# A change to a kernel

A Trainium2 kernel in raw Bass for eight cores. Each change is traced through the code before it is run; then its result is given, and at the end why.

## The inputs

From the reference program:

~~~python
kernel_name = 'mk_macaron_d1_jaxref_2048_7c9bac'
def setup_inputs(seed: int = 0):
    np.random.seed(seed)
    _w = jnp.asarray
    def _L0_attn_setup():
        import jax, jax.numpy as jnp
        import numpy as np
        import math
        EMBED_DIM = 2048
        NUM_HEADS = 32
        GROUPS = 4
        HEAD_DIM = EMBED_DIM // NUM_HEADS
        HPG = NUM_HEADS // GROUPS
        key = jax.random.key(seed)
        k_x, k_wq, k_bq, k_wkv, k_bkv = jax.random.split(key, 5)
        B, L = (4, 4096)
        scale = 1.0 / math.sqrt(EMBED_DIM)
        return {'x': jax.random.normal(k_x, (B, L, EMBED_DIM), dtype=jnp.float32), 'Wq': jax.random.normal(k_wq, (EMBED_DIM, EMBED_DIM), dtype=jnp.float32) * scale, 'bq': jax.random.normal(k_bq, (EMBED_DIM,), dtype=jnp.float32) * 0.01, 'Wkv': jax.random.normal(k_wkv, (EMBED_DIM, 2 * HEAD_DIM * GROUPS), dtype=jnp.float32) * scale, 'bkv': jax.random.normal(k_bkv, (2 * HEAD_DIM * GROUPS,), dtype=jnp.float32) * 0.01}
    _L0_attn_in = _L0_attn_setup()
    def _L0_ffn_setup():
        import jax, jax.numpy as jnp
        import numpy as np
        ZERO_POINT = 128.0
        def _dequant(wq, scale):
            return (wq.astype(jnp.float32) - ZERO_POINT) * scale[:, None]
        key = jax.random.key(seed)
        ks = jax.random.split(key, 7)
        H, I = (2048, 8192)
        B, S = (2, 2048)
        hidden_state = jax.random.normal(ks[0], (B, S, H), dtype=jnp.float32)
        gate_w = jax.random.randint(ks[1], (I, H), 0, 256, dtype=jnp.int32)
        up_w = jax.random.randint(ks[2], (I, H), 0, 256, dtype=jnp.int32)
        down_w = jax.random.randint(ks[3], (H, I), 0, 256, dtype=jnp.int32)
        gate_scale = jax.random.uniform(ks[4], (I,), dtype=jnp.float32) * 0.02
        up_scale = jax.random.uniform(ks[5], (I,), dtype=jnp.float32) * 0.02
        down_scale = jax.random.uniform(ks[6], (H,), dtype=jnp.float32) * 0.02
        return {'hidden_state': hidden_state, 'gate_w': gate_w, 'gate_scale': gate_scale, 'up_w': up_w, 'up_scale': up_scale, 'down_w': down_w, 'down_scale': down_scale}
    _L0_ffn_in = _L0_ffn_setup()
    _d = {
        "L0_attn_x": _L0_attn_in["x"],
        "L0_attn_Wq": _L0_attn_in["Wq"],
        "L0_attn_bq": _L0_attn_in["bq"],
        "L0_attn_Wkv": _L0_attn_in["Wkv"],
        "L0_attn_bkv": _L0_attn_in["bkv"],
        "L0_ffn_gate_w": _L0_ffn_in["gate_w"],
        "L0_ffn_gate_scale": _L0_ffn_in["gate_scale"],
        "L0_ffn_up_w": _L0_ffn_in["up_w"],
        "L0_ffn_up_scale": _L0_ffn_in["up_scale"],
        "L0_ffn_down_w": _L0_ffn_in["down_w"],
        "L0_ffn_down_scale": _L0_ffn_in["down_scale"],
    }
    _x0 = _d["L0_attn_x"]
    _d["L0_attn_x"] = jax.random.normal(jax.random.fold_in(jax.random.key(seed), 1), (1, 16384, 2048), dtype=_x0.dtype)
    del _x0
    return _d
~~~

## The kernel

This version passes the check below. Parts that the changes do not touch are left out, as marked.

~~~python
import contextlib
import numpy as np
import concourse.bass as bass
import concourse.mybir as mybir
from concourse.bass_utils import run_bass_kernel_spmd
F32 = mybir.dt.float32
BF16 = mybir.dt.bfloat16
F16 = mybir.dt.float16
I32 = mybir.dt.int32
AF = mybir.ActivationFunctionType
ALU = mybir.AluOpType
N_CORES = 8
T, D, I, G, HD = 2048, 2048, 8192, 4, 64
TT = 1024
HT = TT // 2
KB = D // 128
NCK = 4
IB = I // 128 // NCK
NP = IB // 2
SLAB = 16 * 128
CST = 3 * NP
NS = NCK * CST
SETW = 7 * 1024
NR = 4
GH = D // HD
EPS = 1e-5
GU_PROD = ((0, 0, 0, True), (1, 5, 4, True), (2, 4, 3, True), (0, 1, 1, False),
           (3, 2, 5, True), (2, 6, 2, False), (3, 3, 6, False))
DN_PROD = ((1, 5, 0, True), (0, 4, 1, True), (2, 6, 4, True), (1, 3, 3, False),
# ... lines 30 to 36 stand in the diff
    [("kv", g) for g in range(4)] + [("q", b) for b in range(10)] + [("ln", 0), ("ln", 1)]
    + [("q", b) for b in range(10, 16)],
)
ATT_FROM = (0, 2, 4, 5, 7, 8, 10, 12, 13, 15, 16)
A_ATT = {4 + i: range(ATT_FROM[i], ATT_FROM[i + 1]) for i in range(10)}
A_P1 = ({p: range(4 * p, 4 * p + 4) for p in range(8)},
        {p: range(2 * r.start, 2 * r.stop) for p, r in A_ATT.items()})
A_P2 = ({p: range(4 * p - 52, 4 * p - 48) for p in range(13, 21)},
        {16: range(0, 4), 17: range(4, 8), 18: range(8, 12), 19: range(12, 16), 20: range(16, 24), 21: range(24, 32)})
C_GS, C_US, C_DS, C_BQ, C_BKV, C_IND = 0, 64, 128, 144, 160, 164
C_N = C_IND + 16 * GH
C_ONE, C_DS2 = C_N, C_N + 128
CON_N = C_DS2 + 16
def set_number(f, c, w):
    return f * NS + c * CST + w
def from_ints(s):
    return s < NS
def kept(s):
    return s < NS
INT_ORDER = {s: n for n, s in enumerate(s for s in range(2 * NS) if from_ints(s))}
LOADS, INT_LOADS, STORES = {}, {}, {}
for _s in range(4 * NS):
# ... lines 59 to 61 left out
    STORES[_s] = 16 * sum(kept(z) for z in _same)
def sums_done(s):
    c, w = divmod(s, CST)
    if w < 2 * NP:
        return 64 * c + 3 * (w + 1), 32 * c + w + 1
    return 64 * c + 48 + 2 * (w - 2 * NP + 1), 32 * c + 16 + 2 * (w - 2 * NP + 1)
# ... lines 68 to 72 left out
def for_ffn(n):
    return n in (0, 1, 4, 5)
def unit(n, half, u):
    if half == 0 and in_ffn(n):
        return u % 16, u // 16
    if half == 1 and for_ffn(n):
# ... lines 79 to 94 left out
def host_prep(x, Wq, bq, Wkv, bkv, gw, gs, uw, us, dw, ds):
    x = np.asarray(x, dtype=np.float32).reshape(N_CORES, 2, TT, KB, 128)
    xt = np.ascontiguousarray(x.transpose(0, 1, 3, 4, 2))
    wint = np.empty((NCK, CST, 128, 2, 16, 128), dtype=np.int32)
    for m, W in enumerate((gw, uw)):
        s = slab_layout(np.asarray(W)).reshape(NCK, 2, NP, 128, 16, 128)
        wint[:, m:2 * NP:2] = s.transpose(0, 2, 3, 1, 4, 5)
    s = slab_layout(np.asarray(dw)).reshape(2, NP, 128, NCK, 16, 128)
    wint[:, 2 * NP:] = s.transpose(3, 1, 2, 0, 4, 5)
# ... lines 104 to 116 left out
    shared = dict(wint=wint.reshape(NS, 128, 2 * SLAB),
# ... lines 118 to 120 left out
def build_program():
    nc = bass.Bass("TRN2", target_bir_lowering=False)
    d_x = nc.dram_tensor("x", [2, KB, 128, TT], F32, kind="ExternalInput").ap()
    d_wint = nc.dram_tensor("wint", [NS, 128, 2 * SLAB], I32, kind="ExternalInput").ap()
    d_watt = nc.dram_tensor("watt", [20, 128, SLAB], F32, kind="ExternalInput").ap()
    d_con = nc.dram_tensor("con", [128, C_N], F32, kind="ExternalInput").ap()
    d_xo = nc.dram_tensor("xo", [2, KB, 128, TT], F32, kind="ExternalOutput").ap()
    d_wb = nc.dram_tensor("wb", [NS, 128, 2 * SLAB], BF16, kind="Internal").ap()
    d_y = nc.dram_tensor("y", [4, 128, 8 * HT], BF16, kind="Internal").ap()
    d_at = nc.dram_tensor("at", [2, GH, TT], F32, kind="Internal").ap()
    with contextlib.ExitStack() as stack:
        e = stack.enter_context
        Z = e(nc.sbuf_tensor("Z", [128, 112 * HT], BF16))
        WS = e(nc.sbuf_tensor("WS", [128, 3 * SETW], BF16))
        STG = e(nc.sbuf_tensor("STG", [128, 3 * 1024], F32))
        SG = e(nc.sbuf_tensor("SG", [128, 7 * HT], F32))
        RES = e(nc.sbuf_tensor("RES", [128, NR * TT], F32))
        MR = e(nc.sbuf_tensor("MR", [128, 2 * TT], F32))
        CON = e(nc.sbuf_tensor("CON", [128, CON_N], F32))
        PS = e(nc.psum_tensor("PS", [128, 4096], F32))
        zb, ws, stg, sg, res, mr, con, ps = (X[:] for X in (Z, WS, STG, SG, RES, MR, CON, PS))
        zh = Z[:].bitcast(F16)
        zf = Z[:].bitcast(F32)
        wh = WS[:].bitcast(F16)
        stg_b = STG[:].bitcast(BF16)
        stg_h = STG[:].bitcast(F16)
# ... lines 147 to 153 stand in the diff
                     "lx0 lx1 lx2 lx3 yst0 yst1 yst2 yst3 yld ls1 lsq ls2 lps lmn lms lst lve lsd lrs lxc lny yct "
                     "akv adk apr psc as8 ad0 aex arc aat ats abl0 abl1 amu aou").split():
            sem[name] = e(nc.semaphore(name))
        def yc(q, k):
            o = (q * 8 + k) * HT
            return zh[:, o:o + HT]
        def ya(n, k, t):
            o = (0 if n == 2 else 56 * HT) + k * TT + t * HT
            return zb[:, o:o + HT]
        def hc(q, j):
            o = 56 * HT + (j * 7 + q) * HT
            return zb[:, o:o + HT]
        def kk_ap(g):
            o = 48 * 256 + g * TT if g < 2 else 88 * 256 + (g - 2) * TT
            return zf[:, o:o + TT]
        def vv_ap(a, g):
            o = (32 if a == 0 else 96) * 256 + g * TT
            return zf[:, o:o + TT]
        def x0_ap(k, t):
            if k < 14:
                o = 56 * 256 + k * TT + t * HT
                return zf[:, o:o + HT]
            o = (k - 14) * TT + t * HT
            return res[:, o:o + HT]
        def sg_ap(i):
            return sg[:, i * HT:(i + 1) * HT]
        s1, g11, up_u, up_v, ga_u, ga_v, ga_c = (sg_ap(i) for i in range(7))
        att = sg[:, 4 * HT:6 * HT]
        def sq_ap(n, i):
            return stg[:, 2 * TT + i * HT:2 * TT + (i + 1) * HT]
        def x_ap(n, half, u):
            if n == 0:
                return x0_ap(*unit(n, half, u))
            if (n, half) == (4, 0):
                return res_ap(128 + u // 2, u % 2, u % 2 + 1)
# ... lines 189 to 194 stand in the diff
        def y_mem(n, u):
            k, t = unit(n, 1, u)
            if for_ffn(n):
                return d_y[((0, 3), (1, 2))[k // 8][t]][:, (k % 8) * HT:(k % 8 + 1) * HT]
            o = (k % 4) * TT + t * HT
            return d_y[k // 4][:, o:o + HT]
        def mean(t):
            return mr[:, t * HT:(t + 1) * HT]
        def rstd(t):
            return mr[:, TT + t * HT:TT + (t + 1) * HT]
        def wq_ap(s, i, view):
            o = (s % 3) * SETW + i * 1024
            return view[:, o:o + 1024]
        def view_of(s):
            return wh if s % CST < 2 * NP else ws
        def raw_ap(s):
            o = (s % 3) * SETW
            return ws[:, o:o + 2 * SLAB]
# ... lines 213 to 217 left out
        def pair(p):
            return ps[:, p * TT:(p + 1) * TT]
        def out_q(f, c, p, which):
            return (0, 64, 160, 224)[f] + 16 * c + 2 * p + which
        def res_ap(q, t0, t1):
            o = (q % NR) * TT
            return res[:, o + t0 * HT:o + t1 * HT]
        def gac_done(q):
            return 16 * (q // NR + 1)
        def gac_wait_all(E, count):
            for r in range(NR):
                E.wait_ge(sem[f"gac{r}"], 16 * ((count - r + NR - 1) // NR))
        with nc.Block() as block:
            @block.sync
            def _(sync):
                def x_load(n, half, u):
                    k, t = unit(n, half, u)
                    r = x_ring(n)
                    if u >= r:
                        if half == 0:
                            sync.wait_ge(sem["ls1"], 32 * n + u - r + 1)
                            sync.wait_ge(sem["lsq"], 32 * n + u - r + 1)
                        else:
# ... lines 241 to 246 stand in the diff
                    if half == 0 and u == 0:
                        if n == 2:
                            gac_wait_all(sync, 64)
                        if n == 3:
                            gac_wait_all(sync, 128)
                            sync.wait_ge(sem["hup"], 4 * 64)
                        if n == 5:
                            gac_wait_all(sync, 160)
                            sync.wait_ge(sem["aou"], 32)
                    if n == 4 and u == 0:
                        gac_wait_all(sync, 144)
                    src = d_x if n == 1 else d_xo
                    sync.dma_start(out=x_ap(n, half, u), in_=src[LN_TILE[n], k][:, t * HT:(t + 1) * HT]).then_inc(
                        sem[f"lx{u % r}"], 16)
                def y_store(n, u):
                    sync.wait_ge(sem["lny"], 32 * n + u + 1)
                    mem = y_mem(n, u)
                    src = stg_b[:, 4 * TT + (u % 4) * HT:4 * TT + (u % 4 + 1) * HT]
                    sync.dma_start(out=mem, in_=src).then_inc(sem[f"yst{u % 4}"], 16)
                def y_loads(n, f):
                    for r in range(4):
                        sync.wait_ge(sem[f"yst{r}"], 128 * (Y_ORDER[n] + 1))
                    sync.wait_ge(sem["pmd"], 7 * set_number(f, 3, 2 * NP))
                    for q in range(4):
                        o = ((0, 1, 2, 5)[q] if for_ffn(n) else q) * 8 * HT
                        sync.dma_start(out=zb[:, o:o + 8 * HT], in_=d_y[q]).then_inc(sem["yld"], 16)
                def xa_load(b):
                    q = 128 + b
                    sync.wait_ge(sem[f"gac{q % NR}"], gac_done(q - NR))
                    if b >= NR:
# ... lines 277 to 285 stand in the diff
                    else:
                        sync.wait_ge(sem["pmd"], 7 * (s - 2))
                    if s < 3 * NS:
                        k = s % NS if kept(s % NS) else NS + s % NS
                        sync.wait_ge(sem[f"wst{k % 3}"], STORES[k])
                    sync.dma_start(out=raw_ap(s), in_=d_wb[s % NS]).then_inc(sem[f"wld{s % 3}"], 16)
                def weights(s):
# ... lines 293 to 300 stand in the diff
                        sync.dma_start(out=d_at[a], in_=ab[0:GH, TT:2 * TT]).then_inc(sem["ats"], 16)
                        sync.wait_ge(sem["ats"], 16 * (a + 1))
                    if b >= 2:
                        sync.wait_ge(sem["aou"], 16 * a + b - 1)
                    o = (b % 2) * TT
                    for h in range(2):
                        row = d_at[a, 2 * b + h:2 * b + h + 1].broadcast_to([64, TT])
                        sync.dma_start(out=ab[64 * h:64 * h + 64, o:o + TT], in_=row).then_inc(
                            sem[f"abl{b % 2}"], 16)
                sync.dma_start(out=con[:, 0:C_N], in_=d_con).then_inc(sem["cld"], 16)
# ... lines 311 to 317 stand in the diff
                        for p in range(22):
                            for u in A_P1[0].get(p, ()):
                                x_load(3, 0, u)
                            for u in A_P2[0].get(p, ()):
                                x_load(3, 1, u)
                        for b in range(NR):
                            xa_load(b)
                        spread(0, 0)
                        spread(0, 1)
                        for b in range(2, 16):
                            spread(0, b)
                            if b + 2 < 16:
                                xa_load(b + 2)
                        for u in range(16):
                            x_load(4, 1, u)
                        load(2 * NS)
                        for u in range(16, 20):
                            x_load(4, 1, u)
                        load(2 * NS + 1)
                        for u in range(20, 32):
                            x_load(4, 1, u)
# ... lines 339 to 357 stand in the diff
                                if w == 17:
                                    y_loads(n, f)
                gac_wait_all(sync, 288)
            @block.tensor
            def _(tensor):
                def products(s, base, table, moving, before):
                    view = view_of(s)
                    for i, (b, wq, mv, opens) in enumerate(table):
                        w = wq_ap(s, wq, view)
                        for k in range(8):
                            before(i, k)
                            mm = tensor.matmul(bank(base + b), w[:, k * 128:(k + 1) * 128], moving(mv, k),
# ... lines 370 to 372 left out
                def gate_up(f, c, j, m):
# ... lines 374 to 376 left out
                    n = F_PHASE[f]
                    first = c == 0 and j == 0 and m == 0
                    def banks_free():
# ... lines 380 to 387 left out
                        elif P > 0:
                            d = P - 2 + m
                            tensor.wait_ge(sem["dne"], 6 * (d + 1))
                            tensor.wait_ge(sem["dna"], 4 * d + 2)
# ... lines 392 to 395 left out
                    def before(i, k):
                        if i == 0:
# ... lines 398 to 402 left out
                            if first and n not in Y_ORDER:
                                tensor.wait_ge(sem["lny"], 32 * n + 4 * k + 1)
# ... lines 405 to 418 left out
                def down(f, c, p):
                    s = set_number(f, c, 2 * NP + p)
                    d = 32 * f + 8 * c + p
                    last = 32 * f + 8 * c + 7
                    def before(i, k):
                        if k == 0 and i == 0:
                            tensor.wait_ge(sem["wcs"], sums_done(s)[0])
                            if p >= 2:
                                tensor.wait_ge(sem["dne"], 6 * (d - 1))
                                tensor.wait_ge(sem["dna"], 4 * (d - 2) + 2)
# ... lines 429 to 454 left out
                def feed_forward(f):
                    for c in range(NCK):
                        for j in range(NP):
                            gate_up(f, c, j, 0)
                            gate_up(f, c, j, 1)
                        for p in range(NP):
                            down(f, c, p)
                        if f < 3 and c in (1, 2):
                            d = 32 * f + 8 * c + 7
                            tensor.wait_ge(sem["dne"], 6 * d + 4)
                            tensor.wait_ge(sem["dna"], 4 * d + 2)
                            ln_half(F_PHASE[f] + 1, c - 1, 4)
# ... lines 467 to 473 left out
                def score(a, b):
# ... lines 475 to 477 left out
                    o = (b % 2) * TT
# ... lines 479 to 484 left out
                def attention(a):
# ... lines 486 to 488 left out
                    else:
                        tensor.wait_ge(sem["lny"], 32 * (n + 1))
                    if a == 0:
                        tensor.wait_ge(sem["dne"], 6 * 64)
                        tensor.wait_ge(sem["dna"], 4 * 64)
# ... lines 494 to 514 left out
                tensor.wait_ge(sem["cld"], 16)
                tensor.wait_ge(sem["cds"], 2)
                ln_half(0, 0, 4)
                ln_half(0, 1, 6)
                feed_forward(0)
                feed_forward(1)
                attention(0)
                attention(1)
                feed_forward(2)
                feed_forward(3)
            @block.scalar
            def _(scalar):
                def convert(s, quarters):
                    for r in quarters:
                        scalar.wait_ge(sem[f"wli{s % 3}"], INT_LOADS[s])
                        scalar.activation(out=wq_ap(s, r, view_of(s)), in_=wq_ap(s, r, view_of(s)),
                                          func=AF.Copy, bias=-128.0).then_inc(sem["cvt"], 1)
# ... lines 532 to 540 stand in the diff
                        scalar.wait_ge(sem[f"x0{k // 2}"], 32)
                    elif n == 4:
                        scalar.wait_ge(sem["aou"], k + 1)
                    else:
                        scalar.wait_ge(sem[f"lx{u % x_ring(n)}"], X_LOADS[n, 0, u])
                    if u == 0 and n in (2, 3, 5):
                        for r in range(4):
                            scalar.wait_ge(sem[f"yst{r}"], 128 * (1 if n == 2 else 2))
                    if k == 0:
                        if n > 0:
                            scalar.wait_ge(sem["lny"], 32 * n)
                        dst = rstd(t)
                    else:
                        if u >= 2:
                            scalar.wait_ge(sem["ls2"], 32 * n + u - 1)
                        dst = sq_ap(n, u % 2)
                    scalar.activation(out=dst, in_=x_ap(n, 0, u), func=AF.Square).then_inc(sem["lsq"], 1)
# ... lines 558 to 563 left out
                def gate(f, c, j):
# ... lines 565 to 568 left out
                    if stats:
                        mean_of(F_PHASE[f] + 1, c - 2, 4)
                    if j > 0:
                        scalar.wait_ge(sem["hup"], 4 * (P - 1) + 3)
                    elif f == 2 and c == 0:
                        scalar.wait_ge(sem["psc"], 32)
                    elif P > 0:
                        scalar.wait_ge(sem["dne"], 6 * (P - 1) + 1)
                    scalar.wait_ge(sem["pmd"], 7 * s + 1)
                    scalar.activation(out=s1, in_=bank(0), func=AF.Copy).then_inc(sem["s1c"], 1)
                    convert_rest(s)
                    if stats:
                        deviation(F_PHASE[f] + 1, c - 2)
                    scalar.wait_ge(sem["pmd"], 7 * s + 4)
                    if P > 0:
                        scalar.wait_ge(sem["hup"], 4 * (P - 1) + 1)
# ... lines 585 to 590 stand in the diff
                    scalar.activation(out=ga_c, in_=ga_c, func=AF.Silu, scale=lo).then_inc(sem["gsl"], 1)
                    scalar.wait_ge(sem["ued"], 5 * g + 5)
                    scalar.activation(out=ga_u, in_=ga_u, func=AF.Silu, scale=hi).then_inc(sem["gsl"], 1)
                    convert_first(s)
                def up(f, c, j):
                    s = set_number(f, c, 2 * j + 1)
                    g = 2 * (32 * f + 8 * c + j) + 1
                    scalar.wait_ge(sem["ued"], 5 * (g - 1) + 1)
# ... lines 599 to 604 stand in the diff
                    d = 32 * f + 8 * c + p
                    b0 = 4 * (p % 2)
                    if p == 0:
                        scalar.wait_ge(sem["hup"], 4 * d + 32)
                    else:
                        scalar.wait_ge(sem["dne"], 6 * (d - 1) + 1)
# ... lines 611 to 619 stand in the diff
                    scalar.wait_ge(sem["dne"], 6 * d + 3)
                    scalar.activation(out=res_ap(q1, 0, 1), in_=bank(b0 + 1), func=AF.Copy, scale=hi).then_inc(
                        sem["dna"], 1)
                    scalar.wait_ge(sem["dne"], 6 * d + 4)
                    scalar.activation(out=res_ap(q0, 1, 2), in_=bank(b0), func=AF.Copy, scale=lo).then_inc(
                        sem["dna"], 1)
                    scalar.wait_ge(sem["dne"], 6 * d + 5)
                    scalar.activation(out=res_ap(q1, 1, 2), in_=res_ap(q1, 1, 2), func=AF.Copy, scale=hi).then_inc(
                        sem["dna"], 1)
                    scalar.wait_ge(sem["dne"], 6 * d + 6)
                    scalar.activation(out=res_ap(q0, 0, 1), in_=res_ap(q0, 0, 1), func=AF.Copy, scale=lo).then_inc(
                        sem["dna"], 1)
                    convert_first(s)
                def scores(a):
# ... lines 634 to 636 left out
                    else:
                        scalar.wait_ge(sem["lny"], 32 * 3)
                    scalar.activation(out=ab[0:GH, 0:TT], in_=ps[0:GH, 3072:4096], func=AF.Copy,
                                      scale=1.0 / 8.0).then_inc(sem["as8"], 1)
                def exponential(a):
                    scalar.wait_ge(sem["ad0"], a + 1)
                    scalar.activation(out=ab[0:GH, 0:TT], in_=ab[0:GH, TT:2 * TT], func=AF.Exp).then_inc(
                        sem["aex"], 1)
                scalar.wait_ge(sem["cld"], 16)
                scalar.activation(out=con[:, C_DS2:C_DS2 + 16], in_=con[:, C_DS:C_DS + 16], func=AF.Copy,
                                  scale=0.5).then_inc(sem["cds"], 1)
                for u in range(32):
                    square(0, u)
                    if u % 4 == 3 and u >= 15:
                        convert(0, ((2, 3, 0, 1, None)[(u - 15) // 4],) if u < 31 else ())
                mean_of(0, 0, 4)
# ... lines 653 to 658 stand in the diff
                        for a in range(2):
                            for pos, (what, m) in enumerate(A_POS[a]):
                                if a == 1 and pos == 1:
                                    exponential(0)
                                if what == "kv":
                                    scalar.wait_ge(sem["wfa"], 20 * a + m + 1)
                                    if a == 1:
                                        scalar.wait_ge(sem["apr"], 16)
                                    for p0, dst in ((0, kk_ap(m)), (64, vv_ap(a, m))):
                                        scalar.activation(
                                            out=dst[p0:p0 + 64], in_=pair(pos % 3)[p0:p0 + 64],
                                            func=AF.Identity,
# ... lines 671 to 677 left out
                                for u in A_P1[a].get(pos, ()):
                                    square(3 + a, u)
# ... lines 680 to 683 left out
                    for c in range(NCK):
                        for j in range(NP):
# ... lines 686 to 689 left out
                        for p in range(NP):
                            down(f, c, p)
            @block.vector
            def _(vector):
                def sums(n, u):
                    k, t = unit(n, 0, u)
                    x = x_ap(n, 0, u)
                    if n == 0:
                        vector.wait_ge(sem[f"x0{k // 2}"], 32)
                    elif n == 4:
                        vector.wait_ge(sem["aou"], k + 1)
                    else:
                        vector.wait_ge(sem[f"lx{u % x_ring(n)}"], X_LOADS[n, 0, u])
                    if k == 0:
                        if n > 0:
                            vector.wait_ge(sem["lxc"], 32 * n)
                        vector.tensor_copy(mean(t), x).then_inc(sem["ls1"], 1)
                        vector.wait_ge(sem["lsq"], 32 * n + u + 1)
                        vector.sem_inc(sem["ls2"], 1)
                        return
                    vector.wait_ge(sem["ls1"], 32 * n + u)
                    vector.tensor_add(mean(t), mean(t), x).then_inc(sem["ls1"], 1)
                    vector.wait_ge(sem["lsq"], 32 * n + u + 1)
                    vector.wait_ge(sem["ls2"], 32 * n + u)
                    vector.tensor_add(rstd(t), rstd(t), sq_ap(n, u % 2)).then_inc(sem["ls2"], 1)
# ... lines 715 to 736 left out
                def scale(n, u):
# ... lines 738 to 743 left out
                    elif for_ffn(n):
# ... lines 745 to 747 left out
                    vector.tensor_mul(dst, x_ap(n, 1, u), rstd(t)).then_inc(sem["lny"], 1)
                def normalise(n, units):
                    for u in units:
# ... lines 751 to 755 left out
                        if for_ffn(n) and n not in Y_ORDER and u % 4 == 3:
                            vector.wait_ge(sem["lny"], 32 * n + u + 1)
# ... lines 758 to 766 left out
                def arrived(s, quarters):
                    if from_ints(s):
                        vector.wait_ge(sem["cvt"], 4 * INT_ORDER[s] + quarters)
                    else:
                        vector.wait_ge(sem[f"wld{s % 3}"], LOADS[s])
                def sums_apart(s, step):
                    v = view_of(s)
                    before = sums_done(s)[0]
                    if s % CST < 2 * NP:
# ... lines 776 to 794 left out
                def sums_in_place(s):
                    v = view_of(s)
                    if kept(s):
                        vector.wait_ge(sem[f"wst{s % 3}"], STORES[s])
                    if s % CST < 2 * NP:
# ... lines 800 to 803 left out
                def next_sums(s, step):
                    if s + 1 < 4 * NS and s + 1 != 2 * NS:
# ... lines 806 to 860 left out
                def slot_free(q):
                    if q >= NR:
                        vector.wait_ge(sem[f"gac{q % NR}"], gac_done(q - NR))
                def down(f, c, p, between):
                    s = set_number(f, c, 2 * NP + p)
                    d = 32 * f + 8 * c + p
                    a, b, cc, dd = (bank(4 * (p % 2) + i) for i in range(4))
                    q1, q0 = out_q(f, c, p, 0), out_q(f, c, p, 1)
                    A, B = res_ap(q1, 1, 2), res_ap(q0, 0, 1)
# ... lines 870 to 876 left out
                    slot_free(q0)
                    vector.tensor_sub(B, cc, A).then_inc(sem["dne"], 1)
                    for step in range(3):
                        next_sums(s, step)
                    between()
                    vector.wait_ge(sem["pmd"], 7 * s + 4)
                    vector.wait_ge(sem["dne"], 6 * d + 2)
                    vector.tensor_add(B, b, B).then_inc(sem["dne"], 1)
                    vector.wait_ge(sem["pmd"], 7 * s + 5)
                    vector.tensor_sub(A, a, A).then_inc(sem["dne"], 1)
                    vector.wait_ge(sem["pmd"], 7 * s + 6)
                    vector.wait_ge(sem["dne"], 6 * d + 4)
# ... lines 889 to 894 stand in the diff
                        vector.wait_ge(sem["adk"], 128 * (a + 1))
                    vector.wait_ge(sem["wfa"], 20 * a + 5 + b)
                    if 16 * a + b >= 2:
                        vector.wait_ge(sem["psc"], 16 * a + b - 1)
                    vector.scalar_tensor_tensor(
                        out=sg[:, o:o + TT], in0=pair(p), scalar=con[:, C_BQ + b:C_BQ + b + 1],
                        in1=kk_ap(b // 4), op0=ALU.add, op1=ALU.mult).then_inc(sem["apr"], 1)
                def softmax(a):
                    vector.wait_ge(sem["as8"], a + 1)
                    vector.tensor_sub(ab[0:GH, TT:2 * TT], ab[0:GH, 0:TT], ab[0:GH, 0:TT]).then_inc(
                        sem["ad0"], 1)
                    vector.wait_ge(sem["aex"], a + 1)
                    vector.reciprocal(ab[0:GH, TT:2 * TT], ab[0:GH, 0:TT]).then_inc(sem["arc"], 1)
                    vector.wait_ge(sem["arc"], a + 1)
                    vector.tensor_mul(ab[0:GH, TT:2 * TT], ab[0:GH, TT:2 * TT], ab[0:GH, 0:TT]).then_inc(
                        sem["aat"], 1)
                def attend(a, b):
# ... lines 912 to 915 left out
                    if a == 1:
                        vector.tensor_mul(res_ap(q, 0, 2), ab[:, (b % 2) * TT:(b % 2 + 1) * TT],
                                          vv_ap(a, b // 4)).then_inc(sem["aou"], 1)
                        return
                    vector.tensor_mul(att, ab[:, (b % 2) * TT:(b % 2 + 1) * TT], vv_ap(a, b // 4)).then_inc(
                        sem["amu"], 1)
                    vector.wait_ge(sem["amu"], b + 1)
                    vector.wait_ge(sem[f"xa{b % NR}"], 16 * (b // NR + 1))
                    vector.tensor_add(res_ap(q, 0, 2), res_ap(q, 0, 2), att).then_inc(sem["aou"], 1)
                vector.memset(ones, 1.0).then_inc(sem["cds"], 1)
                for u in range(32):
                    sums(0, u)
# ... lines 928 to 934 left out
                for f in range(4):
                    n = F_PHASE[f] + 1
                    if f == 2:
                        for a in range(2):
                            if a == 0:
                                vector.wait_ge(sem["pmd"], 7 * 2 * NS)
                            for pos, (what, m) in enumerate(A_POS[a]):
                                if what == "q":
                                    score_product(a, m, pos % 3)
                                if a == 1:
                                    if pos == 1:
                                        softmax(0)
                                    for b in A_ATT.get(pos, ()):
                                        attend(0, b)
                                        sums(4, 2 * b)
                                        sums(4, 2 * b + 1)
                                else:
                                    for u in A_P1[0].get(pos, ()):
                                        sums(3, u)
# ... lines 954 to 959 left out
                        for step in range(3):
                            sums_apart(2 * NS, step)
                    for c in range(NCK):
                        for j in range(NP):
                            if j == 0 and (f, c) not in ((0, 0), (2, 0)):
                                vector.wait_ge(sem["pmd"], 7 * set_number(f, c, 0))
                            if j == 0 and f == 2 and c == 0:
                                vector.wait_ge(sem["wfa"], 40)
                            stats = j == 0 and f < 3 and c in (2, 3)
                            if stats:
                                variance(n, c - 2, 4)
                            gate_up(f, c, j, 0)
                            if stats:
                                inverse(n, c - 2)
# ... lines 974 to 982 stand in the diff
                                if j == 0:
                                    softmax(1)
                                elif j < 5:
                                    attend(1, 4 * j - 2)
# ... lines 987 to 1002 stand in the diff
                    if s >= 3:
                        gpsimd.wait_ge(sem["pmd"], 7 * (s - 2))
                    o = (s % 3) * SETW
                    gpsimd.dma_start(out=view_of(s)[:, o:o + 2 * SLAB], in_=d_wint[s % NS]).then_inc(
                        sem[f"wli{s % 3}"], 16)
                def accumulate(q, tile, d):
                    gpsimd.dma_start(out=d_xo[tile, d], in_=res_ap(q, 0, 2),
                                     accum_op=ALU.add).then_inc(sem[f"gac{q % NR}"], 16)
                def outputs(f, c, p):
# ... lines 1012 to 1021 stand in the diff
                    else:
                        gpsimd.wait_ge(sem["wfa"], z - 8 if z < 36 else z - 2)
                    gpsimd.dma_start(out=wa_ap(z), in_=d_watt[z % 20]).then_inc(sem[f"wla{a_ring(z)}"], 16)
                int_load(0)
                int_load(1)
                for f in range(4):
                    if f == 2:
                        z = 0
                        for a in range(2):
                            for pos, (what, m) in enumerate(A_POS[a]):
                                if what != "ln":
                                    if 9 <= z + 7 < 36:
# ... lines 1034 to 1037 left out
                                if a == 1:
                                    for b in A_ATT.get(pos, ()):
                                        gpsimd.wait_ge(sem["aou"], b + 1)
                                        gpsimd.dma_start(out=d_xo[0, b], in_=res_ap(128 + b, 0, 2)).then_inc(
                                            sem[f"gac{b % NR}"], 16)
                    for c in range(NCK):
                        for w in range(CST):
                            s = set_number(f, c, w)
                            if s + 2 < 2 * NS and from_ints(s + 2):
                                int_load(s + 2)
                            if f == 2 and c == 0 and 2 <= w < 10:
                                for b in (2 * w - 4, 2 * w - 3):
                                    gpsimd.wait_ge(sem["aou"], 16 + b + 1)
                                    accumulate(144 + b, 1, b)
                            if w == 0 and c > 0:
                                outputs(f, c - 1, NP - 1)
                            if w > 2 * NP:
                                outputs(f, c, w - 2 * NP - 1)
# ... lines 1056 to 1058 left out
                    outputs(f, 3, NP - 1)
# ... lines 1060 to 1074 left out
~~~

## The check

Each version is built for the chip and then run in the instruction-level simulator with its race detector on. The run must end, and the outputs must be finite and agree with the reference within bounds. A version can fail by a data race, a semaphore race, a deadlock, NaN or inf, wrong values, a read of memory that it has not written, or a refusal by the build. The simulator fills memory that was never written with NaN and refuses most reads of bytes that still belong to an earlier tile.

## Change 1, to the kernel above

~~~diff
--- before.py
+++ after.py
@@ -30,7 +30,7 @@
            (0, 0, 2, False), (2, 2, 5, False), (3, 1, 6, True))
 LN_TILE = (0, 1, 0, 1, 0, 1)
 F_PHASE = (0, 1, 4, 5)
-P1_AT = (0, 3, 6, 8, 10, 12, 14, 15, 16)
+P1_SET = 4
 A_POS = (
     [("kv", g) for g in range(4)] + [("q", b) for b in range(6)] + [("ln", 0), ("ln", 1)]
     + [("q", b) for b in range(6, 16)],
@@ -147,7 +147,7 @@
         ones = con[:, C_ONE:C_ONE + 128]
         ab = stg[:, 0:2 * TT]
         sem = {}
-        for name in ("cld cds x00 x01 x02 x03 x04 x05 x06 x07 xcp xa0 xa1 xa2 xa3 "
+        for name in ("cld cds x00 x01 x02 x03 x04 x05 x06 x07 xi0 xi1 xad xa0 xa1 xa2 xa3 "
                      "wli0 wli1 wli2 cvt wst0 wst1 wst2 wld0 wld1 wld2 "
                      "wla0 wla1 wla2 wla3 wla4 wla5 wla6 wla7 wla8 wcs wc3 pmd wfa "
                      "s1c ued gsl hup hcb dne dna gac0 gac1 gac2 gac3 "
@@ -189,6 +189,8 @@
             if n in (3, 4):
                 return sg_ap(4 + u % 3)
             return stg[:, (u % 4) * HT:(u % 4 + 1) * HT]
+        def xi_ap(e):
+            return stg[:, (e % 2) * TT:(e % 2 + 1) * TT]
         def y_ap(n, u):
             o = 4 * TT + (u % 4) * HT
             return (stg_h if for_ffn(n) else stg_b)[:, o:o + HT]
@@ -241,6 +243,8 @@
                             sync.wait_ge(sem["lny"], 32 * n + u - r + 1)
                     elif half == 0:
                         sync.wait_ge(sem["lny"], 32 * n)
+                        if n < 3:
+                            sync.wait_ge(sem["xad"], 16 * n)
                     else:
                         sync.wait_ge(sem["ls1"], 32 * n + 32)
                         sync.wait_ge(sem["lsq"], 32 * n + 32)
@@ -277,9 +281,6 @@
                         sync.wait_ge(sem["ls1"], 32 * 4 + 2 * (b - NR) + 2)
                         sync.wait_ge(sem["lsq"], 32 * 4 + 2 * (b - NR) + 2)
                     sync.dma_start(out=res_ap(q, 0, 2), in_=d_xo[0, b]).then_inc(sem[f"xa{b % NR}"], 16)
-                def keep(s):
-                    sync.wait_ge(sem["cvt"], 4 * INT_ORDER[s] + 4)
-                    sync.dma_start(out=d_wb[s % NS], in_=raw_ap(s)).then_inc(sem[f"wst{s % 3}"], 16)
                 def load(s):
                     if 2 * NS <= s < 2 * NS + 3:
                         sync.wait_ge(sem["wfa"], (30, 33, 40)[s - 2 * NS])
@@ -293,8 +294,14 @@
                     n = s + 2
                     if n < 4 * NS and not 2 * NS <= n < 2 * NS + 2 and not from_ints(n):
                         load(n)
-                    if s + 1 < 2 * NS and kept(s + 1):
-                        keep(s + 1)
+                def x_first(f, e):
+                    if f == 1 and e < 2:
+                        sync.wait_ge(sem["lny"], 32 * 2)
+                    q = 16 * f + e
+                    if q >= 2:
+                        sync.wait_ge(sem["xad"], q - 1)
+                    d = e // 2 + 8 * (e % 2 == 0)
+                    sync.dma_start(out=xi_ap(e), in_=d_x[f, d]).then_inc(sem[f"xi{e % 2}"], 16)
                 def spread(a, b):
                     if b == 0:
                         sync.wait_ge(sem["aat"], a + 1)
@@ -311,7 +318,6 @@
                 for k in range(KB):
                     dst = zf[:, 56 * 256 + k * TT:56 * 256 + (k + 1) * TT] if k < 14 else res[:, (k - 14) * TT:(k - 13) * TT]
                     sync.dma_start(out=dst, in_=d_x[0, k]).then_inc(sem[f"x0{k // 2}"], 16)
-                keep(0)
                 for f in range(4):
                     n = F_PHASE[f] + 1
                     if f == 2:
@@ -339,19 +345,21 @@
                     for c in range(NCK):
                         for w in range(CST):
                             weights(set_number(f, c, w))
-                            if f < 2 and c == 0 and w < KB:
-                                sync.dma_start(out=d_xo[f, w], in_=d_x[f, w]).then_inc(sem["xcp"], 16)
+                            if f < 2 and c == 0 and w >= 2 * NP:
+                                x_first(f, 2 * w - 4 * NP)
+                                x_first(f, 2 * w - 4 * NP + 1)
                             if f == 2 and c == 0 and 2 <= w < 10:
                                 spread(1, 2 * w - 4)
                                 spread(1, 2 * w - 3)
-                            p = w - 2 * NP
-                            if f < 3 and c in (1, 2) and p >= 0:
-                                for u in range(P1_AT[p], P1_AT[p + 1]):
-                                    x_load(n, 0, 16 * (c - 1) + u)
+                            if f < 3 and c in (1, 2) and 0 <= w - P1_SET + 2 < 16:
+                                x_load(n, 0, 16 * (c - 1) + w - P1_SET + 2)
+                            if f < 3 and c == 2 and w == CST - 1:
+                                x_load(n, 1, 0)
+                                x_load(n, 1, 1)
                             if f < 3 and c == 3:
-                                if p < 0:
-                                    x_load(n, 1, 2 * w)
-                                    x_load(n, 1, 2 * w + 1)
+                                if w < 15:
+                                    x_load(n, 1, 2 * w + 2)
+                                    x_load(n, 1, 2 * w + 3)
                                 if 1 <= w <= 16:
                                     y_store(n, 2 * w - 2)
                                     y_store(n, 2 * w - 1)
@@ -532,9 +540,17 @@
                 def convert_first(s):
                     if s + 2 < 2 * NS and from_ints(s + 2):
                         convert(s + 2, (2, 3))
+                def keep(s):
+                    scalar.wait_ge(sem["cvt"], 4 * INT_ORDER[s] + 4)
+                    scalar.dma_start(out=d_wb[s % NS], in_=raw_ap(s)).then_inc(sem[f"wst{s % 3}"], 16)
                 def convert_rest(s):
                     if s + 1 < 2 * NS and from_ints(s + 1):
                         convert(s + 1, (0, 1))
+                        if kept(s + 1):
+                            keep(s + 1)
+                def norm_square(f, c, w):
+                    if f < 3 and c in (1, 2) and 0 <= w - P1_SET < 16:
+                        square(F_PHASE[f] + 1, 16 * (c - 1) + w - P1_SET)
                 def square(n, u):
                     k, t = unit(n, 0, u)
                     if n == 0:
@@ -585,6 +601,7 @@
                     lo = con[:, C_GS + 16 * c + j:C_GS + 16 * c + j + 1]
                     hi = con[:, C_GS + 16 * c + j + 8:C_GS + 16 * c + j + 9]
                     scalar.activation(out=g11, in_=bank(0), func=AF.Silu, scale=lo).then_inc(sem["gsl"], 1)
+                    norm_square(f, c, 2 * j)
                     scalar.wait_ge(sem["ued"], 5 * g + 3)
                     scalar.activation(out=ga_v, in_=ga_v, func=AF.Silu, scale=hi).then_inc(sem["gsl"], 1)
                     scalar.wait_ge(sem["ued"], 5 * g + 4)
@@ -599,6 +616,7 @@
                     scalar.wait_ge(sem["pmd"], 7 * s + 1)
                     scalar.activation(out=s1, in_=bank(4), func=AF.Copy).then_inc(sem["s1c"], 1)
                     convert_rest(s)
+                    norm_square(f, c, 2 * j + 1)
                     convert_first(s)
                 def down(f, c, p):
                     s = set_number(f, c, 2 * NP + p)
@@ -611,9 +629,7 @@
                     scalar.wait_ge(sem["pmd"], 7 * s + 1)
                     scalar.activation(out=s1, in_=bank(b0 + 1), func=AF.Copy).then_inc(sem["s1c"], 1)
                     convert_rest(s)
-                    if f < 3 and c in (1, 2):
-                        for u in range(P1_AT[p], P1_AT[p + 1]):
-                            square(F_PHASE[f] + 1, 16 * (c - 1) + u)
+                    norm_square(f, c, 2 * NP + p)
                     lo = con[:, C_DS2 + p:C_DS2 + p + 1]
                     hi = con[:, C_DS2 + p + 8:C_DS2 + p + 9]
                     q1, q0 = out_q(f, c, p, 0), out_q(f, c, p, 1)
@@ -653,6 +669,7 @@
                 mean_of(0, 1, 6)
                 deviation(0, 0)
                 deviation(0, 1)
+                keep(0)
                 convert(1, (2, 3))
                 for f in range(4):
                     if f == 2:
@@ -889,6 +906,16 @@
                     vector.tensor_add(A, cc, A).then_inc(sem["dne"], 1)
                     vector.wait_ge(sem["pmd"], 7 * s + 7)
                     vector.tensor_add(B, dd, B).then_inc(sem["dne"], 1)
+                def add_tile(f, p):
+                    for which in range(2):
+                        e = 2 * p + which
+                        q = out_q(f, 0, p, which)
+                        vector.wait_ge(sem["dna"], 4 * (32 * f + p) + 3 + which)
+                        vector.wait_ge(sem[f"xi{e % 2}"], 16 * (8 * f + p + 1))
+                        vector.tensor_add(res_ap(q, 0, 2), res_ap(q, 0, 2), xi_ap(e)).then_inc(sem["xad"], 1)
+                def norm_unit(f, c, w):
+                    if f < 3 and c in (1, 2) and 0 <= w - P1_SET < 16:
+                        sums(F_PHASE[f] + 1, 16 * (c - 1) + w - P1_SET)
                 def score_product(a, b, p):
                     o = (b % 2) * TT
                     if b == 0:
@@ -974,9 +1001,11 @@
                             if f == 2 and c == 0 and 1 <= j < 5:
                                 attend(1, 4 * j - 4)
                                 attend(1, 4 * j - 3)
+                            norm_unit(f, c, 2 * j)
                             if f < 3 and c == 3:
                                 normalise(n, range(4 * j, 4 * j + 2))
                             gate_up(f, c, j, 1)
+                            norm_unit(f, c, 2 * j + 1)
                             if f < 3 and c == 3:
                                 normalise(n, range(4 * j + 2, 4 * j + 4))
                             if f == 2 and c == 0:
@@ -987,16 +1016,16 @@
                                     attend(1, 4 * j - 1)
                         for p in range(NP):
                             def between():
-                                if f == 3:
-                                    return
-                                if c in (1, 2):
-                                    for u in range(P1_AT[p], P1_AT[p + 1]):
-                                        sums(n, 16 * (c - 1) + u)
-                                if c == 3 and p >= 4 and for_ffn(n):
+                                if f < 2 and c == 0 and p > 0:
+                                    add_tile(f, p - 1)
+                                norm_unit(f, c, 2 * NP + p)
+                                if f < 3 and c == 3 and p >= 4 and for_ffn(n):
                                     vector.wait_ge(sem["yld"], 64 * (Y_ORDER[n] + 1))
                                     combine_y(n, 2 * p - 8)
                                     combine_y(n, 2 * p - 7)
                             down(f, c, p, between)
+                        if f < 2 and c == 0:
+                            add_tile(f, NP - 1)
             @block.gpsimd
             def _(gpsimd):
                 def int_load(s):
@@ -1012,10 +1041,12 @@
                     for which in range(2):
                         q = out_q(f, c, p, which)
                         d = p + 8 * (1 - which)
-                        if f < 2 and c == 0 and p == 0 and which == 0:
-                            gpsimd.wait_ge(sem["xcp"], 256 * (f + 1))
-                        gpsimd.wait_ge(sem["dna"], 4 * (32 * f + 8 * c + p) + 3 + which)
-                        accumulate(q, f % 2, d)
+                        if f < 2 and c == 0:
+                            gpsimd.wait_ge(sem["xad"], 16 * f + 2 * p + which + 1)
+                            gpsimd.dma_start(out=d_xo[f, d], in_=res_ap(q, 0, 2)).then_inc(sem[f"gac{q % NR}"], 16)
+                        else:
+                            gpsimd.wait_ge(sem["dna"], 4 * (32 * f + 8 * c + p) + 3 + which)
+                            accumulate(q, f % 2, d)
                 def attention_slab(z):
                     if z < 9:
                         gpsimd.wait_ge(sem["pmd"], 7 * (2 * NS - 2 + z // 3))
~~~

### Trace

1. The diff in order.
- `P1_AT` becomes `P1_SET = 4`.
- `xcp` goes; `xi0`, `xi1`, `xad` come.
- `xi_ap(e)` names `stg` columns 0 to 1023 or 1024 to 2047.
- `x_load` gains an `xad` wait for n below 3.
- `keep` moves from sync to scalar.
- `x_first` loads `d_x` tiles on sync, replacing the DRAM-to-DRAM copy.
- LN loads move to sets w = 2..17 of c = 1, 2, and half-1 loads two units earlier.
- `norm_square` and `norm_unit` spread squares and sums over w = 4..19.
- `add_tile` adds x into `res`.
- `outputs` stores plainly at c = 0 of f = 0, 1, with `xad` as its gate.

2. Constants. KB = 16, IB = 16, NP = 8, CST = 24, NS = 96. `stg` has 3072 fp32 columns: xi takes 0..2047, `sq_ap` and `y_ap` take 2048..3071. Two more semaphores net changes no space. Every new operand is SBUF or DRAM; the new add has both SBUF inputs starting at partition 0, so the quadrant hazard for two-input VectorE operations in the Trainium skill's VectorE page does not arise.

3. Does x meet the right output tile? `x_first` uses `d = e // 2 + 8 * (e % 2 == 0)`. With e = 2p + which, e = 0 gives 8, e = 1 gives 0, e = 14 gives 15, e = 15 gives 7. `outputs` uses `p + 8 * (1 - which)`: 8, 0, 15, 7. All 16 d of both tiles get a plain store, so `d_xo` is written before it is accumulated into.

4. The xi ring. `x_first(f, e)` waits `xad >= q - 1` with q = 16f + e. For f = 0, e = 2 waits 1, the add of e = 0, which was the last reader of slot 0; e = 15 waits 14, the add of e = 13. For f = 1, e = 0 and 1 also wait `lny >= 64`, the last scaling of n = 1, whose x ring covers the same columns. The add waits `xi{which} >= 16 * (8 * f + p + 1)`: 16 at f = 0, p = 0; 128 at p = 7; 144 at f = 1, p = 0. One transfer per semaphore is in flight, since the next needs the previous add, which waited for the full 16. That keeps the DMA page's rule on shared semaphores.

5. Can LN loads overwrite xi before it is read? n = 1 loads in f = 0, c = 1; units 0 to 3 wait `xad >= 16`, all sixteen adds of f = 0. n = 2 waits 32. Later ring trips follow through `ls1` and `lsq`. During f = 0, c = 0 nothing else printed holds columns 0..2047: n = 0 reads `x0_ap`, and its squares sit from 2048. For n = 5, `aou >= 32` and `gac_wait_all(sync, 160)` still stand before the first load, so the attention use of `ab` has ended.

6. Is `res` complete when x is added? `add_tile` waits `dna >= 4 * (32 * f + p) + 3 + which`. Scalar's four increments per down are q1 low, q0 high, q1 high, q0 low. So 3 covers both halves of q1 and 4 covers both halves of q0. The store then waits `xad >= 16 * f + 2 * p + which + 1`, the matching add. Slot reuse goes through `slot_free(q)` on `gac`, which the plain store increments exactly as the accumulate did.

7. Could the accumulate of c = 1 overtake the plain store of c = 0 on the same DRAM tile? The Trainium skill's DMA page gives no order between DMAs of one queue. Tile q and its successor q + 16 lie four ring trips apart. Before vector writes q + 16 it has waited for the `gac` counts of q, q + 4, q + 8 and q + 12 in turn, and the accumulate follows that vector work through `dna`. Store completion therefore precedes the accumulate.

8. Deadlock around `add_tile`. Vector in down p calls `add_tile(f, p - 1)` in `between()`. Scalar's last scale in down p - 1 needs `dne` up to 6d + 6 for d of p - 1, already issued by vector. Slot check: down p = 2 needs stores q = 0, 1, whose adds came in down 1; gpsimd issues `outputs(f, 0, 0)` at w = 17, after its `int_load(s + 2)` waits only for sets through 16. Sync in f = 1, w = 18 loads set 20, then waits `xad >= 16 + 3`, met by the add of p = 1 in down 2. Down 2 first does `next_sums` for set 19, loaded at w = 17. At w = 23, e = 14 waits for the add of e = 12, made in down 7, whose next set was loaded at w = 22. The last add, `add_tile(f, NP - 1)`, follows the loop and needs e = 14 and 15, already releasable. No cycle appears.

9. `keep` on scalar. At the start set 0 has four `cvt` increments, so `keep(0)` waits 4. In gate s = 0, quarters 0, 1 of set 1 bring `cvt` to 8, and `keep(1)` waits 4·1 + 4 = 8. Then `convert_first` adds quarters of set 2 (10), the up set raises it to 12, and `keep(2)` waits 12. Set 95 is kept from `convert_rest(94)`. Does losing sync's program order expose the later read of `d_wb`? `load` waits `wst{k % 3} >= STORES[k]`, and `sums_in_place` waits `wst` before overwriting the raw slot. Both hold across engines.

10. Moved statistics. Unit u = 16(c - 1) + w - 4 is squared in set w, and loaded at w - 2. At w = 4 of c = 1, u = 0 was issued at sync w = 2; the middle trip w = 12 uses u = 8, issued at w = 10, its slot needing unit 4 from w = 8; the last, w = 19, uses u = 15 from w = 17. Scalar's `ls2 >= 32n + u - 1` needs unit u - 2, summed two sets earlier. Vector's `lsq >= 32n + u + 1` needs scalar's square of the same set, which follows in gate after the first Silu. Vector calls `norm_unit` after `gate_up` and thus after serving scalar's `ued` waits; scalar's square needs no later vector work. In down, both sit before the second half.

11. Do the c = 2 squares touch the half-0 statistics in flight? `variance`, `mean_of`, `deviation` and `inverse` of t = 0 run at j = 0, before set 1; squares begin at w = 4 and are of t = 1. The bodies of variance and inverse are left out; their printed calls name t = 0.

12. Half-1 loads. At c = 2, w = 23, units 0, 1 wait all 32 `ls1` and `lsq`, the last made at w = 19. At c = 3, w = 0 loads 2, 3; w = 14 loads 30, 31, waiting `lny` for units through 27 (up to 32n + 28), normalised by set 13. The count is 2 + 30 = 32, each once. `y_store` still follows its own `lny` waits.

13. Weighing. No printed line shows a missing wait, a wrong index or a cycle. The riskiest new access is xi sharing columns with the LN ring; `sync.wait_ge(sem["xad"], 16 * n)` and the `lny >= 64` wait close it on both sides. The forecast is that the run ends with agreeing outputs; the remaining doubt lies in the left-out statistics bodies.

Verdict before the run: it passes the check (chance of passing: 84 in 100).

### Result

The version passed the check. It also gave the right result on a Trainium2 chip.

## Why change 1 passed

A near version failed with a data race:

~~~text
RaceCondition: Single-core race (core 0)
WRITE(STG) without proper synchronization with prior op WRITE(STG) that updates xi0 to 128, but this WRITE only waited on xi0 >= 112. Both are SDMA packets (numbered per (queue, engine) ring, over the whole run, in the order their producers registered them): prior is packets on HWDGE queue of SP (qSPDynamicHW) engines 0,1,2,3,4,5,6,7,8,9,10,11,12,13,14,15 (#31 on engine 0); current is packets on HWDGE queue of SP (qSPDynamicHW) engines 0,1,2,3,4,5,6,7,8,9,10,11,12,13,14,15 (#33 on engine 0): same ring (engine 0), but no packet from #31 up to (not including) #33 carries DMB or WB, and a bit on  [cut]
[cut]
~~~

From that version to this one:

~~~diff
--- before.py
+++ after.py
@@ -244,4 +244,6 @@
                     elif half == 0:
                         sync.wait_ge(sem["lny"], 32 * n)
+                        if n < 3:
+                            sync.wait_ge(sem["xad"], 16 * n)
                     else:
                         sync.wait_ge(sem["ls1"], 32 * n + 32)
~~~

The fragile place is `stg` columns 0 to 2047, which `xi_ap(e)` and the LN x ring `stg[:, (u % 4) * HT:(u % 4 + 1) * HT]` now share. The first four LN loads of n = 1 and n = 2 now write over xi slots. Their older wait, `lny >= 32 * n`, speaks only of the previous norm and says nothing about the x tiles.

The added line `sync.wait_ge(sem["xad"], 16 * n)` closes it: 16 for n = 1, 32 for n = 2. The sixteenth add of a phase comes after VectorE's waits on `xi0` and `xi1` for that phase's loads, so all of them have landed and been read.

The near version lacks these two lines. Its message says a write to STG waited only for `xi0 >= 112` while the prior write takes `xi0` to 128. 128 is the eighth `xi0` load of f = 0, e = 14. The later write is #33, two after #31 on SP's queue: e = 15 comes between, and the next DMA that sync issues is the first LN load of n = 1, into slot 0. 112 is what sync had learned through `xad >= 13` before issuing e = 14. The rule, that DMAs on one queue finish in no fixed order and need the completion semaphore, is on the DMA page; the message adds that no packet from #31 up to #33 carries DMB or WB.

The trace in hindsight. The forecast was right. Step 5 decided it: `xad >= 16` and 32 before the LN ring reuses the xi columns, the exact lines that the near version lacks. Step 8's "met by the add of p = 1 in down 2" holds: at w = 18, e = 4 and 5 wait `xad >= 16 + 3` and `16 + 4`, that is the adds of e = 2 and 3, which are p = 1 in down 2. Steps 8 and 11 leaned on left-out bodies: the rest of `next_sums`, and the statistics of `variance` and `inverse`. The pass settles both doubts for the simulator, and the chip run gave right results.

To carry over. When a new DMA buffer is laid over columns that a later DMA ring on the same queue refills, check that the ring's first loads wait for the new buffer's last readers, not just for the ring's own previous users.
